# A change to a kernel

A Trainium2 kernel in raw Bass. Each change is traced through the code before it is run; then its result is given, and at the end why.

## The inputs

From the reference program:

~~~python
kernel_name = 'mk_conv_seq_d2_conv_nhwc512_r2_66afb5'
~~~

The reference program's inputs, by name, type and shape:

~~~text
x: float32 [2, 32, 32, 256]
L0_conv_gamma: float32 [256]
L0_conv_beta: float32 [256]
L0_conv_wq: float32 [256, 256]
L0_conv_bq: float32 [256]
L0_conv_wk: float32 [256, 256]
L0_conv_bk: float32 [256]
L0_conv_wv: float32 [256, 256]
L0_conv_bv: float32 [256]
L0_conv_wp: float32 [256, 256]
L0_conv_bp: float32 [256]
L1_conv_gn_gamma: float32 [256]
L1_conv_gn_beta: float32 [256]
L1_conv_wq: float32 [256, 256]
L1_conv_bq: float32 [256]
L1_conv_wk: float32 [256, 256]
L1_conv_bk: float32 [256]
L1_conv_wv: float32 [256, 256]
L1_conv_bv: float32 [256]
L1_conv_wo: float32 [256, 256]
L1_conv_bo: float32 [256]
~~~

## The kernel

This version passes the check below. Parts that the changes do not touch are left out, as marked.

~~~python
from contextlib import ExitStack
import concourse.bass as bass
from concourse import mybir
F32 = mybir.dt.float32
F32R = mybir.dt.float32r
ALU = mybir.AluOpType
ACT = mybir.ActivationFunctionType
AX_X = mybir.AxisListType.X
P = 128
GROUPS = 32
EPS = (1e-5, 1e-6)
BANK = 512
VECTORS = ("gamma", "beta", "bv", "bq", "bk", "bp")
WIDE = VECTORS[3:]
def two_attention_layers(nc, x, layers, vectors, out):
    IMAGES, N, C = x.shape
    LAYERS = len(layers)
    UNITS = IMAGES * LAYERS
    KC = C // P
    NB = N // P
    HALVES = N // BANK
    CHUNKS = UNITS * HALVES
    QB = BANK // P
    PER_GROUP = C // GROUPS
    WX = C + 2
    VX = 2 * C + 2
    SCALE = C ** -0.5
    NV = len(VECTORS)
    NR = NB // 2
    TQ = KC * HALVES
    RING = 4
    TILES = 12
    assert C == 256 and N == 1024 and IMAGES == 2 and LAYERS == 2
    x_rows = x.rearrange("b (p k) c -> b p k c", k=NB)
    vectors_of_layer = vectors.rearrange("(a l v) c -> a l v c", a=1, v=NV)
    out_rows = out.rearrange("b (p k) c -> b p k c", k=NB)
    def tile_of(c, kb):
        return (c * NB + kb) % TILES
    ring_order = [("t", 0, h, k) for h in range(HALVES) for k in range(KC)]
# ... lines 40 to 53 left out
    with ExitStack() as ctx:
        def sb(name, shape, dt=F32, stack=ctx):
            return stack.enter_context(nc.sbuf_tensor(name, shape, dt))
        def ps(name):
            return ctx.enter_context(nc.psum_tensor(name, [P, BANK], F32))
        def sem(name):
            return ctx.enter_context(nc.semaphore(name))
# ... lines 61 to 64 left out
        vec_cols = sb("vec_cols", [P, KC, LAYERS * NV])
# ... lines 66 to 69 left out
        U0, D0, NATT = 0, KC, KC + 1
        att = sb("att", [P, LAYERS, NATT])
        eps = sb("eps", [P, LAYERS])
        out_bias = sb("out_bias", [P, LAYERS, C])
        xraw = sb("xraw", [P, KC, N])
# ... lines 75 to 78 left out
        V = [sb(f"V{i}", [P, NB, VX], F32R) for i in range(2)]
        w_row = sb("w_row", [P, NB])
        R = sb("R", [P, BANK])
# ... lines 82 to 84 left out
        S = sb("S", [P, TILES, BANK])
        row_inv = sb("row_inv", [P, 2])
        bn = sb("bn", [P, KC, NR, 6])
# ... lines 88 to 97 left out
        gain = sb("gain", [P, KC])
        gain_mean = sb("gain_mean", [P, KC])
        shift = sb("shift", [P, KC])
        with ExitStack() as early:
            w_raw = {(l, k): sb(f"w_{k}{l}", [P, KC, C], stack=early)
                     for l in range(LAYERS) for k in ("wq", "wk", "wv", "wp")}
            vec_rows = sb("vec_rows", [LAYERS * NV, C], stack=early)
            wide = sb("wide", [P, LAYERS, len(WIDE), C], stack=early)
            wqT = sb("wqT", [P, LAYERS, KC, C], stack=early)
            wkT_bk = sb("wkT_bk", [P, LAYERS, KC, C + 1], stack=early)
            wvT = sb("wvT", [P, LAYERS, KC, C], stack=early)
            products = sb("products", [P, LAYERS, NATT, C], stack=early)
        P_hi = sb("P_hi", [P, TILES, BANK], F32R)
        P_lo = sb("P_lo", [P, TILES, BANK], F32R)
        ring = [ps(f"ring{i}") for i in range(RING)]
        O = [ps(f"O{i}") for i in range(2)]
        X = ps("X")
        Z = ps("Z")
        def bank_of(*tile):
            return ring[ring_place[tile] % RING]
        def output_bank(c, j):
            return bank_of("O", c, j) if ("O", c, j) in ring_place else O[j % 2]
        ld_x = [[sem(f"ld_x{b}_{r}") for r in range(NR)] for b in range(IMAGES)]
        ld_w = {(l, k): sem(f"ld_{k}{l}") for l in range(LAYERS) for k in ("wq", "wk", "wv", "wp")}
        ld_vec = sem("ld_vec")
        ld_wide = [sem(f"ld_wide{l}") for l in range(LAYERS)]
        stored = sem("stored")
        po_const = sem("po_const")
        po_bk = sem("po_bk")
# ... lines 127 to 134 left out
        pe_xT = sem("pe_xT")
# ... lines 136 to 144 left out
        ac_A = sem("ac_A")
        ac_Wx = sem("ac_Wx")
        ac_xT = sem("ac_xT")
        ac_xh = sem("ac_xh")
        ac_t = sem("ac_t")
        ac_V = sem("ac_V")
        ac_S = sem("ac_S")
# ... lines 152 to 155 left out
        dv_A = sem("dv_A")
        dv_Wx = sem("dv_Wx")
        dv_ob = sem("dv_ob")
        dv_att = sem("dv_att")
        dv_bn = sem("dv_bn")
        dv_stat = sem("dv_stat")
        dv_xn = sem("dv_xn")
# ... lines 163 to 171 left out
        AGGR, DEV, DEV2, VARC, VARE, R0SQ, RERR, RSTD, GAIN, GMUL, SHIFT = range(1, 12)
        STAT = SHIFT
        def count_R(c, kb):
            return c * (NB - 1) + kb
        block = ctx.enter_context(nc.Block())
        @block.sync
        def _(sp):
            def load_image(b):
                for r in range(NR):
                    sp.dma_start(xnat[:, b, 2 * r:2 * r + 2, :], x_rows[b, :, 2 * r:2 * r + 2, :]
                                 ).then_inc(ld_x[b][r], 16)
            def load_weights(l, names):
                for name in names:
                    sp.dma_start(w_raw[l, name][:], layers[l][name].rearrange("(k p) d -> p k d", p=P)
                                 ).then_inc(ld_w[l, name], 16)
            def load_wide(l):
                at = VECTORS.index(WIDE[0])
                sp.dma_start(wide[:, l], vectors_of_layer[:, l, at:at + len(WIDE), :].to_broadcast([P, len(WIDE), C])
                             ).then_inc(ld_wide[l], 16)
            load_image(0)
            load_weights(0, ("wq", "wk"))
            load_wide(0)
            load_weights(0, ("wv", "wp"))
            load_weights(1, ("wq", "wk", "wv", "wp"))
            load_wide(1)
            load_image(1)
            for u in range(UNITS - IMAGES, UNITS):
                for i in range(NB):
                    sp.wait_ge(dv_O, u * NB + i + 1)
                    sp.dma_start(out_rows[u % IMAGES, :, i, :], xnat[:, u % IMAGES, i, :]).then_inc(stored, 16)
            sp.wait_ge(stored, 16 * IMAGES * NB)
        @block.gpsimd
        def _(pool):
# ... lines 205 to 217 left out
            def power(v):
                pool.wait_ge(dv_stat, v * STAT + VARE)
                nc.gpsimd.tensor_tensor(r0[:], var_e[:], minus_half[:], ALU.pow).then_inc(po_r0, 1)
            def residual(u, i):
                pool.wait_ge(pe_xT, u * NR + i // 2 + 1)
                rows = xnat[:, u % IMAGES, i, :]
                nc.gpsimd.tensor_tensor(rows, rows, out_bias[:, u // IMAGES, :], ALU.add).then_inc(po_resid, 1)
            def p_low(c, kb):
                pool.wait_ge(ac_P, c * NB + kb + 1)
                tile = tile_of(c, kb)
                nc.gpsimd.tensor_tensor(P_lo[:, tile, :], S[:, tile, :], P_hi[:, tile, :].bitcast(F32), ALU.subtract
                                        ).then_inc(po_P, 1)
# ... lines 230 to 232 left out
                nc.gpsimd.tensor_copy(wkT_bk[:, l, :, C], vec_cols[:, :, l * NV + VECTORS.index("bk")]
                                      ).then_inc(po_bk, 1)
            power(0)
            pool.wait_ge(dv_ob, 1)
            for u in range(UNITS):
                for i in range(NB):
# ... lines 239 to 248 left out
        def _(act):
            act.dma_start(vec_rows[:], vectors).then_inc(ld_vec, 16)
            def raw_rows(v, r, bank):
                act.wait_ge(pe_xT, v * NR + r + 1)
                if v:
                    act.wait_ge(dv_xl, v * TQ)
                nc.scalar.copy(xraw[:, :, 2 * r * P:2 * (r + 1) * P], bank[:, :].rearrange("p (k n) -> p k n", k=KC)
                               ).then_inc(ac_xT, 1)
            def weight_transposed(l, n):
                bank, dst = ((O[0], wqT[:, l]), (O[1], wkT_bk[:, l, :, 0:C]), (X, wvT[:, l]))[n]
                act.wait_ge(pe_wT, 3 * l + n + 1)
                nc.scalar.copy(dst, bank[:, :].rearrange("p (k c) -> p k c", k=KC)).then_inc(ac_wT, 1)
            def A_high(l, k):
                bank = (ring if l == 0 else O)[k]
                act.wait_ge(pe_A, KC * l + k + 1)
                nc.scalar.activation(A_hi[:, l, k, :], bank[:, 0:C], ACT.Identity, scale=SCALE)
                nc.scalar.activation(Wx_hi[:, l, k, C:C + 1], bank[:, C:C + 1], ACT.Identity, scale=SCALE
                                     ).then_inc(ac_A, 1)
            def Wx_high(l, k):
                bank = ring[2 + k][:, 0:C] if l == 0 else X[:, k * C:(k + 1) * C]
                act.wait_ge(pe_Wx, KC * l + (k + 1 if l == 0 else KC))
                nc.scalar.copy(Wx_hi[:, l, k, 0:C], bank).then_inc(ac_Wx, 1)
            def xn_high(v, q):
                h, k = divmod(q, KC)
                if v:
                    act.wait_ge(pe_S, v * 2 * NB)
                act.wait_ge(dv_xn, v * TQ + q + 1)
                cols = slice(h * BANK, (h + 1) * BANK)
                nc.scalar.copy(xn_hi[:, k, cols], xraw[:, k, cols]).then_inc(ac_xh, 1)
            for r in range(NR):
                raw_rows(0, r, ring[r])
# ... lines 280 to 291 left out
            xn_high(0, 3)
            def t_high(u, h, k):
                act.wait_ge(pe_t, u * TQ + h * KC + k + 1)
                nc.scalar.activation(t_hi[:, k, h * BANK:(h + 1) * BANK], bank_of("t", u, h, k)[:], ACT.Identity,
                                     bias=att[:, u // IMAGES, U0 + k:U0 + k + 1]).then_inc(ac_t, 1)
            def v_high(u, m):
                if u >= 2:
                    act.wait_ge(pe_O, 2 * (u - 1) * QB)
                act.wait_ge(pe_V, u * NB + m + 1)
                nc.scalar.copy(V[u % 2][:, m, 0:C], bank_of("V", u, m)[:, 0:C]).then_inc(ac_V, 1)
            def score_copy(c, kb):
                if c * NB + kb >= TILES:
                    act.wait_ge(po_P, c * NB + kb - TILES + 1)
                act.wait_ge(pe_S, c * NB + kb + 1)
                nc.scalar.copy(S[:, tile_of(c, kb), :], bank_of("S", c, kb)[:]).then_inc(ac_S, 1)
            def exponentials(c, kb):
                if c * NB + kb >= TILES:
                    act.wait_ge(pe_O, ((c * NB + kb - TILES) // NB + 1) * QB)
                act.wait_ge(dv_D, c * NB + kb + 1)
                tile = tile_of(c, kb)
                nc.scalar.activation(P_hi[:, tile, :], S[:, tile, :], ACT.Exp)
                nc.scalar.activation(S[:, tile, :], S[:, tile, :], ACT.Exp).then_inc(ac_P, 1)
            for k in range(KC):
                t_high(0, 0, k)
            for k in range(KC):
                A_high(1, k)
            for k in range(KC):
                t_high(0, 1, k)
            for k in range(KC):
                Wx_high(1, k)
            for kb in range(NB):
# ... lines 323 to 328 left out
                score_copy(1, kb)
                if kb:
                    exponentials(0, kb - 1)
            for q in range(TQ):
                xn_high(1, q)
            exponentials(0, NB - 1)
            exponentials(1, 0)
            for k in range(KC):
                t_high(1, 0, k)
            for kb in range(1, 4):
                exponentials(1, kb)
            for u in range(1, UNITS):
                before, first, second = 2 * u - 1, 2 * u, 2 * u + 1
                more = u < UNITS - 1
# ... lines 343 to 378 left out
        def _(dve):
# ... lines 380 to 383 left out
            for l in range(LAYERS):
                nc.vector.memset(eps[:, l:l + 1], EPS[l])
                for wx in (Wx_hi, Wx_lo):
                    last = nc.vector.memset(wx[:, l, :, C + 1:WX].bitcast(F32), 0.0)
            last.then_inc(dv_const, 1)
            dve.wait_ge(dv_const, 1)
            def statistics_of(v, r):
                dve.wait_ge(ac_xT, v * NR + r + 1)
                for k in range(KC):
                    last = nc.vector.bn_stats(bn[:, k, r, :], xraw[:, k, 2 * r * P:2 * (r + 1) * P])
                last.then_inc(dv_bn, 1)
            def A_low(l, k):
                bank = (ring if l == 0 else O)[k]
                dve.wait_ge(ac_A, KC * l + k + 1)
                nc.vector.scalar_tensor_tensor(A_lo[:, l, k, :], bank[:, 0:C], SCALE,
                                               A_hi[:, l, k, :].bitcast(F32), ALU.mult, ALU.subtract)
                nc.vector.scalar_tensor_tensor(Wx_lo[:, l, k, C:C + 1], bank[:, C:C + 1], SCALE,
                                               Wx_hi[:, l, k, C:C + 1].bitcast(F32), ALU.mult, ALU.subtract
                                               ).then_inc(dv_A, 1)
            def Wx_low(l, k):
                bank = ring[2 + k][:, 0:C] if l == 0 else X[:, k * C:(k + 1) * C]
                dve.wait_ge(ac_Wx, KC * l + (k + 1 if l == 0 else KC))
                nc.vector.tensor_tensor(Wx_lo[:, l, k, 0:C], bank, Wx_hi[:, l, k, 0:C].bitcast(F32), ALU.subtract
                                        ).then_inc(dv_Wx, 1)
            def attention_vector(l, n):
                bq, bk = (wide[:, l, WIDE.index(name), :] for name in ("bq", "bk"))
                dve.wait_ge(ld_wide[l], 16)
                nc.vector.tensor_tensor_reduce(out=products[:, l, n, :], in0=w_raw[l, "wk"][:, n, :] if n < KC else bk,
                                               in1=bq, scale=SCALE, scalar=0.0, op0=ALU.mult, op1=ALU.add,
                                               accum_out=att[:, l, n:n + 1]).then_inc(dv_att, 1)
            def output_bias(l):
                dve.wait_ge(ld_wide[l], 16)
                dve.wait_ge(pe_ob, LAYERS)
                nc.vector.tensor_tensor(out_bias[:, l, :], Z[:, l * C:(l + 1) * C], wide[:, l, WIDE.index("bp"), :],
                                        ALU.add).then_inc(dv_ob, 1)
            def channel_statistics(v):
                dve.wait_ge(dv_bn, v * NR + NR)
                for k in range(KC):
                    last = nc.vector.bn_aggr(mv[:, k, :], bn[:, k, :, :].rearrange("p b s -> p (b s)"))
                last.then_inc(dv_stat, 1)
            def group_deviation(v):
                at = v * STAT
                dve.wait_ge(pe_gm, v + 1)
                nc.vector.tensor_copy(gmean[:], Z[:, 0:KC])
                dve.wait_ge(dv_stat, at + AGGR)
                nc.vector.tensor_tensor(dev[:], mv[:, :, 0], Z[:, 0:KC], ALU.subtract).then_inc(dv_stat, 1)
                dve.wait_ge(dv_stat, at + DEV)
                nc.vector.tensor_tensor(dev2[:], dev[:], dev[:], ALU.mult).then_inc(dv_stat, 1)
                dve.wait_ge(dv_stat, at + DEV2)
                nc.vector.tensor_tensor(var_c[:], dev2[:], mv[:, :, 1], ALU.add).then_inc(dv_stat, 1)
            def variance(v):
                dve.wait_ge(pe_gv, v + 1)
                nc.vector.tensor_scalar(var_e[:], Z[:, 0:KC], eps[:, v // IMAGES:v // IMAGES + 1], None, ALU.add
                                        ).then_inc(dv_stat, 1)
            def affine_map(v):
                at = v * STAT
                gamma, beta = (vec_cols[:, :, (v // IMAGES) * NV + n] for n in range(2))
                dve.wait_ge(po_r0, v + 1)
                nc.vector.tensor_tensor(r0sq[:], r0[:], r0[:], ALU.mult).then_inc(dv_stat, 1)
                dve.wait_ge(dv_stat, at + R0SQ)
                nc.vector.scalar_tensor_tensor(r_err[:], r0sq[:], -0.5, var_e[:], ALU.mult, ALU.mult
                                               ).then_inc(dv_stat, 1)
                dve.wait_ge(dv_stat, at + RERR)
                nc.vector.scalar_tensor_tensor(rstd[:], r_err[:], 1.5, r0[:], ALU.add, ALU.mult).then_inc(dv_stat, 1)
                dve.wait_ge(dv_stat, at + RSTD)
                nc.vector.tensor_tensor(gain[:], rstd[:], gamma, ALU.mult).then_inc(dv_stat, 1)
                dve.wait_ge(dv_stat, at + GAIN)
                nc.vector.tensor_tensor(gain_mean[:], gain[:], gmean[:], ALU.mult).then_inc(dv_stat, 1)
                dve.wait_ge(dv_stat, at + GMUL)
                nc.vector.tensor_tensor(shift[:], beta, gain_mean[:], ALU.subtract).then_inc(dv_stat, 1)
            def normalise(v, quarters=range(TQ)):
                dve.wait_ge(dv_stat, v * STAT + SHIFT)
                for q in quarters:
                    h, k = divmod(q, KC)
                    cols = slice(h * BANK, (h + 1) * BANK)
                    nc.vector.tensor_scalar(xraw[:, k, cols], xraw[:, k, cols], gain[:, k:k + 1], shift[:, k:k + 1],
                                            ALU.mult, ALU.add).then_inc(dv_xn, 1)
            def xn_low(v, q):
                h, k = divmod(q, KC)
                cols = slice(h * BANK, (h + 1) * BANK)
                dve.wait_ge(ac_xh, v * TQ + q + 1)
                nc.vector.tensor_tensor(xn_lo[:, k, cols], xraw[:, k, cols], xn_hi[:, k, cols].bitcast(F32),
                                        ALU.subtract).then_inc(dv_xl, 1)
# ... lines 467 to 470 left out
                statistics_of(0, r)
            channel_statistics(0)
            group_deviation(0)
            attention_vector(0, 0)
            variance(0)
            A_low(0, 0)
            A_low(0, 1)
            affine_map(0)
            normalise(0, range(0, 2))
            xn_low(0, 0)
            xn_low(0, 1)
            attention_vector(0, 1)
            normalise(0, range(2, 4))
            for k in range(KC):
                Wx_low(0, k)
            xn_low(0, 2)
            xn_low(0, 3)
            attention_vector(0, 2)
            def t_low(u, h, k):
                dve.wait_ge(ac_t, u * TQ + h * KC + k + 1)
                cols = slice(h * BANK, (h + 1) * BANK)
                nc.vector.scalar_tensor_tensor(t_lo[:, k, cols], bank_of("t", u, h, k)[:],
                                               att[:, u // IMAGES, U0 + k:U0 + k + 1],
                                               t_hi[:, k, cols].bitcast(F32), ALU.add, ALU.subtract).then_inc(dv_t, 1)
            def v_low(u, m):
                bank = bank_of("V", u, m)
                dve.wait_ge(ac_V, u * NB + m + 1)
                nc.vector.tensor_tensor(V[u % 2][:, m, C + 2:VX], bank[:, 0:C], V[u % 2][:, m, 0:C].bitcast(F32),
                                        ALU.subtract)
                nc.vector.tensor_scalar(w_row[:, m:m + 1], bank[:, C:C + 1], att[:, u // IMAGES, D0:D0 + 1], None,
                                        ALU.add).then_inc(dv_V, 1)
            def running_max(c, kb):
                dve.wait_ge(ac_S, c * NB + kb + 1)
                if kb > 1:
                    dve.wait_ge(dv_R, count_R(c, kb - 1))
                earlier = R[:] if kb > 1 else S[:, tile_of(c, 0), :]
                nc.vector.tensor_tensor(R[:], bank_of("S", c, kb)[:], earlier, ALU.max).then_inc(dv_R, 1)
            def query_shift(c):
                dve.wait_ge(pe_R, c + 1)
                nc.vector.tensor_reduce(neg_max[:], X[:, :].rearrange("p (j n) -> p j n", j=QB), AX_X, ALU.max,
                                        negate=True).then_inc(dv_max, 1)
                dve.wait_ge(dv_V, c // 2 * NB + (c % 2 + 1) * QB)
                w = w_row[:, (c % 2) * QB:(c % 2 + 1) * QB]
                dve.wait_ge(dv_max, c + 1)
                nc.vector.tensor_tensor(neg_less[:], neg_max[:], w, ALU.subtract).then_inc(dv_shift, 1)
                dve.wait_ge(dv_shift, 2 * c + 1)
                nc.vector.tensor_tensor(neg_shift[:], neg_less[:], w, ALU.add).then_inc(dv_shift, 1)
            def shifted(c, kb):
                dve.wait_ge(pe_M, c + 1)
                tile = S[:, tile_of(c, kb), :]
                nc.vector.tensor_tensor(tile, X[:], tile, ALU.add).then_inc(dv_D, 1)
            def output(c, j):
                n, bank = c * QB + j, output_bank(c, j)
                inv = row_inv[:, n % 2:n % 2 + 1]
                dve.wait_ge(pe_O, n + 1)
                nc.vector.reciprocal(inv, bank[:, C:C + 1]).then_inc(dv_inv, 1)
                dve.wait_ge(po_resid, n + 1)
                dve.wait_ge(dv_inv, n + 1)
                rows = xnat[:, (c // 2) % IMAGES, (c % 2) * QB + j, :]
                nc.vector.scalar_tensor_tensor(rows, bank[:, 0:C], inv, rows, ALU.mult, ALU.add).then_inc(dv_O, 1)
            for k in range(KC):
                t_low(0, 0, k)
            for k in range(KC):
                A_low(1, k)
            for k in range(KC):
                t_low(0, 1, k)
            for k in range(KC):
                Wx_low(1, k)
            for l in range(LAYERS):
                output_bias(l)
            for n in range(NATT):
                attention_vector(1, n)
            for kb in range(1, NB):
                running_max(0, kb)
                if kb <= NR:
# ... lines 546 to 558 left out
            for kb in range(1, NB):
                running_max(1, kb)
                if kb < NB - 1:
                    shifted(0, kb + 1)
                if kb == 3:
                    normalise(1)
            query_shift(1)
            for q in range(TQ):
                xn_low(1, q)
            for kb in range(3):
                shifted(1, kb)
            for k in range(KC):
                t_low(1, 0, k)
            for j in range(QB):
                output(0, j)
            for kb in range(3, 6):
                shifted(1, kb)
            for u in range(1, UNITS):
                before, first, second = 2 * u - 1, 2 * u, 2 * u + 1
# ... lines 578 to 602 left out
                for kb in range(1, NB):
# ... lines 604 to 606 left out
                        if more:
                            statistics_of(u + 1, 3)
                            channel_statistics(u + 1)
                    if more and kb == 4:
                        group_deviation(u + 1)
                    if more and kb == 6:
                        variance(u + 1)
                if more:
                    affine_map(u + 1)
# ... lines 616 to 642 left out
        def _(pe):
            def transpose_weight(l, n):
                name, bank = (("wq", O[0]), ("wk", O[1]), ("wv", X))[n]
                pe.wait_ge(ld_w[l, name], 16)
                if l:
                    pe.wait_ge(ac_wT, n + 1)
                elif name == "wv":
                    pe.wait_ge(dv_vec, 1)
                for kd in range(KC):
                    for kc in range(KC):
                        last = nc.tensor.transpose(bank[:, kd * C + kc * P:kd * C + (kc + 1) * P],
                                                   w_raw[l, name][:, kc, kd * P:(kd + 1) * P], ident[:])
                last.then_inc(pe_wT, 1)
            def A_product(l, mc):
                bank = (ring if l == 0 else O)[mc]
                pe.wait_ge(ac_wT, 3 * l + 2)
                pe.wait_ge(po_bk, l + 1)
                for kd in range(KC):
                    last = nc.tensor.matmul(bank[:, 0:C + 1], wqT[:, l, kd, mc * P:(mc + 1) * P],
                                            wkT_bk[:, l, kd, :], start=(kd == 0), stop=(kd == KC - 1))
                last.then_inc(pe_A, 1)
            def Wx_product(l, mc):
                pe.wait_ge(ac_wT, 3 * l + 3)
                pe.wait_ge(ld_w[l, "wp"], 16)
                bank = ring[2 + mc][:, 0:C] if l == 0 else X[:, mc * C:(mc + 1) * C]
                for kd in range(KC):
                    last = nc.tensor.matmul(bank, wvT[:, l, kd, mc * P:(mc + 1) * P],
                                            w_raw[l, "wp"][:, kd, :], start=(kd == 0), stop=(kd == KC - 1))
                last.then_inc(pe_Wx, 1)
            def output_bias(l):
                pe.wait_ge(ld_w[l, "wp"], 16)
                r = l * NV + VECTORS.index("bv")
                for kd in range(KC):
                    last = nc.tensor.matmul(Z[:, l * C:(l + 1) * C], vec_cols[:, kd, r:r + 1].to_broadcast([P, P]),
                                            w_raw[l, "wp"][:, kd, :], start=(kd == 0), stop=(kd == KC - 1))
                last.then_inc(pe_ob, 1)
            def transpose_rows(bank, v, r):
                for k in range(KC):
                    for i in range(2):
                        last = nc.tensor.transpose(bank[:, (2 * k + i) * P:(2 * k + i + 1) * P],
                                                   xnat[:, v % IMAGES, 2 * r + i, k * P:(k + 1) * P], ident[:])
                last.then_inc(pe_xT, 1)
            def mean_of_groups(v):
                pe.wait_ge(ac_xT, v * NR + NR)
                pe.wait_ge(dv_stat, v * STAT + AGGR)
                nc.tensor.matmul(Z[:, 0:KC], group_mean[:], mv[:, :, 0], start=True, stop=True).then_inc(pe_gm, 1)
            def variance_of_groups(v):
                pe.wait_ge(dv_stat, v * STAT + VARC)
                nc.tensor.matmul(Z[:, 0:KC], group_mean[:], var_c[:], start=True, stop=True).then_inc(pe_gv, 1)
            def keep_running(n):
                for _ in range(n):
                    nc.tensor.matmul(Z[:, 0:P], R[:, 0:P], R[:, 0:P], start=True, stop=True)
            pe.wait_ge(dv_ones, 1)
            keep_running(8)
            pe.wait_ge(po_const, 5)
            for r in range(NR):
                pe.wait_ge(ld_x[0][r], 16)
                transpose_rows(ring[r], 0, r)
                if r == 0:
                    pe.wait_ge(ld_vec, 16)
                    for k in range(KC):
                        last = nc.tensor.transpose(X[:, k * LAYERS * NV:(k + 1) * LAYERS * NV],
                                                   vec_rows[:, k * P:(k + 1) * P], ident[0:LAYERS * NV, 0:LAYERS * NV])
                    last.then_inc(pe_vec, 1)
                if r < NR - 1:
                    keep_running(2)
            transpose_weight(0, 0)
            transpose_weight(0, 1)
            transpose_weight(0, 2)
            mean_of_groups(0)
            A_product(0, 0)
            variance_of_groups(0)
            A_product(0, 1)
            transpose_weight(1, 0)
            transpose_weight(1, 1)
            for mc in range(KC):
                Wx_product(0, mc)
            for mc in range(KC):
                A_product(1, mc)
            def wait_for_bank(*tile):
                n = ring_place[tile] - RING
                if n < 0:
                    return
                kind, *at = ring_order[n]
                if kind == "t":
                    pe.wait_ge(dv_t, at[0] * TQ + at[1] * KC + at[2] + 1)
                elif kind == "V":
                    pe.wait_ge(dv_V, at[0] * NB + at[1] + 1)
                elif kind == "O":
                    pe.wait_ge(dv_O, at[0] * QB + at[1] + 1)
                elif at[1] == 0:
                    pe.wait_ge(ac_S, at[0] * NB + 1)
                else:
                    pe.wait_ge(dv_R, count_R(*at))
            def t_product(u, h, k):
                l = u // IMAGES
                if k == 0:
                    pe.wait_ge(dv_xl, u * TQ + (h + 1) * KC)
                if u == 0:
                    if h == 0:
                        pe.wait_ge(dv_A, KC)
                    else:
                        pe.wait_ge(dv_Wx, KC)
                wait_for_bank("t", u, h, k)
                bank = bank_of("t", u, h, k)
                cols = slice(h * BANK, (h + 1) * BANK)
                mine = slice(k * P, (k + 1) * P)
                for kc in range(KC):
                    nc.tensor.matmul(bank[:], A_lo[:, l, kc, mine], xn_hi[:, kc, cols], start=(kc == 0), stop=False)
                    nc.tensor.matmul(bank[:], A_hi[:, l, kc, mine], xn_lo[:, kc, cols], start=False, stop=False)
                    last = nc.tensor.matmul(bank[:], A_hi[:, l, kc, mine], xn_hi[:, kc, cols],
                                            start=False, stop=(kc == KC - 1))
                last.then_inc(pe_t, 1)
            def values(u, m):
                l = u // IMAGES
                wait_for_bank("V", u, m)
                pe.wait_ge(dv_xl, u * TQ + (m // QB + 1) * KC)
                bank = bank_of("V", u, m)[:, 0:WX]
                rows = slice(m * P, (m + 1) * P)
                for kc in range(KC):
                    nc.tensor.matmul(bank, xn_lo[:, kc, rows], Wx_hi[:, l, kc, :], start=(kc == 0), stop=False)
                    nc.tensor.matmul(bank, xn_hi[:, kc, rows], Wx_lo[:, l, kc, :], start=False, stop=False)
                    last = nc.tensor.matmul(bank, xn_hi[:, kc, rows], Wx_hi[:, l, kc, :],
                                            start=False, stop=(kc == KC - 1))
                last.then_inc(pe_V, 1)
            def scores(c, kb):
                u, h = divmod(c, 2)
                pe.wait_ge(dv_t, u * TQ + (h + 1) * KC)
                wait_for_bank("S", c, kb)
                bank = bank_of("S", c, kb)
                keys = slice(kb * P, (kb + 1) * P)
                cols = slice(h * BANK, (h + 1) * BANK)
                for kc in range(KC):
                    nc.tensor.matmul(bank[:], xn_lo[:, kc, keys], t_hi[:, kc, cols], start=(kc == 0), stop=False)
                    nc.tensor.matmul(bank[:], xn_hi[:, kc, keys], t_lo[:, kc, cols], start=False, stop=False)
                    last = nc.tensor.matmul(bank[:], xn_hi[:, kc, keys], t_hi[:, kc, cols],
                                            start=False, stop=(kc == KC - 1))
                last.then_inc(pe_S, 1)
            def next_rows(v, r):
                if r == 0:
                    pe.wait_ge(dv_stat, (v - 1) * STAT + VARE)
                    pe.wait_ge(dv_ob, LAYERS)
                else:
                    pe.wait_ge(ac_xT, v * NR + r)
                if v < IMAGES:
                    pe.wait_ge(ld_x[v][r], 16)
                else:
                    pe.wait_ge(dv_O, (v - IMAGES) * NB + 2 * r + 2)
                transpose_rows(Z, v, r)
            def maxima_by_query(c):
                pe.wait_ge(dv_R, count_R(c, NB - 1))
                if c:
                    pe.wait_ge(dv_D, c * NB)
                else:
                    pe.wait_ge(dv_Wx, LAYERS * KC)
                for j in range(QB):
                    last = nc.tensor.transpose(X[:, j * P:(j + 1) * P], R[:, j * P:(j + 1) * P], ident[:])
                last.then_inc(pe_R, 1)
            def shift_to_all(c):
                pe.wait_ge(dv_shift, 2 * c + 2)
                for j in range(QB):
                    last = nc.tensor.transpose(X[:, j * P:(j + 1) * P], neg_shift[:, j:j + 1].to_broadcast([P, P]),
                                               ident[:])
                last.then_inc(pe_M, 1)
            def attend(c, j, kb):
                v, tile, mine = V[(c // 2) % 2], tile_of(c, kb), slice(j * P, (j + 1) * P)
                bank = output_bank(c, j)
                nc.tensor.matmul(bank[:, 0:C + 2], P_hi[:, tile, mine], v[:, kb, 0:C + 2], start=(kb == 0), stop=False)
                nc.tensor.matmul(bank[:, 0:C], P_hi[:, tile, mine], v[:, kb, C + 2:VX], start=False, stop=False)
                last = nc.tensor.matmul(bank[:, 0:C + 2], P_lo[:, tile, mine], v[:, kb, 0:C + 2],
                                        start=False, stop=(kb == NB - 1))
                if kb == NB - 1:
                    last.then_inc(pe_O, 1)
            def wait_for_output_bank(c, j):
                if ("O", c, j) in ring_place:
                    wait_for_bank("O", c, j)
                elif c:
                    pe.wait_ge(dv_O, c * QB + j - 1)
                else:
                    pe.wait_ge(dv_A, LAYERS * KC)
            def attention(c, following, before_third, before_last):
                pe.wait_ge(po_P, (c + 1) * NB)
                for j in range(QB):
                    wait_for_output_bank(c, j)
                    for kb in range(NB):
                        attend(c, j, kb)
                    if j == 0:
                        maxima_by_query(following)
                    if j == 1:
                        shift_to_all(following)
                        before_third()
                    if j == 2:
                        before_last()
            def attention_by_keys(c, kb):
                pe.wait_ge(po_P, c * NB + kb + 1)
                for j in range(QB):
                    if kb == 0:
                        wait_for_output_bank(c, j)
                    attend(c, j, kb)
            for k in range(KC):
                t_product(0, 0, k)
            transpose_weight(1, 2)
            pe.wait_ge(dv_stat, VARE)
            for l in range(LAYERS):
                output_bias(l)
            for k in range(KC):
                t_product(0, 1, k)
            for mc in range(KC):
                Wx_product(1, mc)
            for kb in range(NB):
                scores(0, kb)
# ... lines 854 to 856 left out
                    mean_of_groups(1)
            for m in range(NB):
                values(0, m)
                if m == 3:
                    maxima_by_query(0)
                    variance_of_groups(1)
                if m == 6:
                    shift_to_all(0)
            for kb in range(NB):
                scores(1, kb)
            for kb in range(NB):
                attention_by_keys(0, kb)
                if kb == 1:
                    maxima_by_query(1)
                if kb == 3:
                    shift_to_all(1)
                if kb == 6:
                    for k in range(KC):
                        t_product(1, 0, k)
            for u in range(1, UNITS):
                before, first, second = 2 * u - 1, 2 * u, 2 * u + 1
                more = u < UNITS - 1
                def second_half():
                    for k in range(KC):
                        t_product(u, 1, k)
                def third_rows():
                    if more:
                        next_rows(u + 1, 2)
                def next_first_half():
                    if more:
                        for k in range(KC):
                            t_product(u + 1, 0, k)
# ... lines 889 to 895 left out
                for kb in range(NB):
                    scores(second, kb)
                    if kb == 0 and more:
                        next_rows(u + 1, 3)
                    if more and kb == 3:
                        mean_of_groups(u + 1)
                    if more and kb == 5:
                        variance_of_groups(u + 1)
                attention(first, second, lambda: None, next_first_half)
            for kb in range(NB):
# ... lines 906 to 911 left out
def kernel(**inputs):
# ... lines 913 to 918 left out
    def dram(name, a):
        a = _np.ascontiguousarray(a)
        arrays[f"in_{name}"] = a
        return nc.dram_tensor(f"in_{name}", a.shape, _mybir.dt.from_np(a.dtype), kind="ExternalInput").ap()
# ... lines 923 to 925 left out
    out = nc.dram_tensor("out_0", inputs["x"].shape, _mybir.dt.float32, kind="ExternalOutput").ap()
# ... lines 927 to 931 left out
~~~

## The check

Each version is built for the chip and then run in the instruction-level simulator with its race detector on. The run must end, and the outputs must be finite and agree with the reference within bounds. A version can fail by a data race, a semaphore race, a deadlock, NaN or inf, wrong values, a read of memory that it has not written, or a refusal by the build. The simulator fills memory that was never written with NaN and refuses most reads of bytes that still belong to an earlier tile.

## Change 1, to the kernel above

~~~diff
--- before.py
+++ after.py
@@ -11,7 +11,6 @@
 EPS = (1e-5, 1e-6)
 BANK = 512
 VECTORS = ("gamma", "beta", "bv", "bq", "bk", "bp")
-WIDE = VECTORS[3:]
 def two_attention_layers(nc, x, layers, vectors, out):
     IMAGES, N, C = x.shape
     LAYERS = len(layers)
@@ -31,9 +30,9 @@
     RING = 4
     TILES = 12
     assert C == 256 and N == 1024 and IMAGES == 2 and LAYERS == 2
-    x_rows = x.rearrange("b (p k) c -> b p k c", k=NB)
+    x_rows = x.rearrange("b (k p) c -> b p k c", k=NB)
     vectors_of_layer = vectors.rearrange("(a l v) c -> a l v c", a=1, v=NV)
-    out_rows = out.rearrange("b (p k) c -> b p k c", k=NB)
+    out_rows = out.rearrange("b (k p) c -> b p k c", k=NB)
     def tile_of(c, kb):
         return (c * NB + kb) % TILES
     ring_order = [("t", 0, h, k) for h in range(HALVES) for k in range(KC)]
@@ -102,11 +101,10 @@
             w_raw = {(l, k): sb(f"w_{k}{l}", [P, KC, C], stack=early)
                      for l in range(LAYERS) for k in ("wq", "wk", "wv", "wp")}
             vec_rows = sb("vec_rows", [LAYERS * NV, C], stack=early)
-            wide = sb("wide", [P, LAYERS, len(WIDE), C], stack=early)
+            bp_rows = sb("bp_rows", [P, LAYERS, C], stack=early)
             wqT = sb("wqT", [P, LAYERS, KC, C], stack=early)
             wkT_bk = sb("wkT_bk", [P, LAYERS, KC, C + 1], stack=early)
             wvT = sb("wvT", [P, LAYERS, KC, C], stack=early)
-            products = sb("products", [P, LAYERS, NATT, C], stack=early)
         P_hi = sb("P_hi", [P, TILES, BANK], F32R)
         P_lo = sb("P_lo", [P, TILES, BANK], F32R)
         ring = [ps(f"ring{i}") for i in range(RING)]
@@ -120,7 +118,7 @@
         ld_x = [[sem(f"ld_x{b}_{r}") for r in range(NR)] for b in range(IMAGES)]
         ld_w = {(l, k): sem(f"ld_{k}{l}") for l in range(LAYERS) for k in ("wq", "wk", "wv", "wp")}
         ld_vec = sem("ld_vec")
-        ld_wide = [sem(f"ld_wide{l}") for l in range(LAYERS)]
+        ld_bp = sem("ld_bp")
         stored = sem("stored")
         po_const = sem("po_const")
         po_bk = sem("po_bk")
@@ -145,6 +143,7 @@
         ac_A = sem("ac_A")
         ac_Wx = sem("ac_Wx")
         ac_xT = sem("ac_xT")
+        ac_xn = sem("ac_xn")
         ac_xh = sem("ac_xh")
         ac_t = sem("ac_t")
         ac_V = sem("ac_V")
@@ -156,7 +155,6 @@
         dv_A = sem("dv_A")
         dv_Wx = sem("dv_Wx")
         dv_ob = sem("dv_ob")
-        dv_att = sem("dv_att")
         dv_bn = sem("dv_bn")
         dv_stat = sem("dv_stat")
         dv_xn = sem("dv_xn")
@@ -184,16 +182,12 @@
                 for name in names:
                     sp.dma_start(w_raw[l, name][:], layers[l][name].rearrange("(k p) d -> p k d", p=P)
                                  ).then_inc(ld_w[l, name], 16)
-            def load_wide(l):
-                at = VECTORS.index(WIDE[0])
-                sp.dma_start(wide[:, l], vectors_of_layer[:, l, at:at + len(WIDE), :].to_broadcast([P, len(WIDE), C])
-                             ).then_inc(ld_wide[l], 16)
             load_image(0)
-            load_weights(0, ("wq", "wk"))
-            load_wide(0)
-            load_weights(0, ("wv", "wp"))
+            load_weights(0, ("wq", "wk", "wv", "wp"))
             load_weights(1, ("wq", "wk", "wv", "wp"))
-            load_wide(1)
+            for l in range(LAYERS):
+                sp.dma_start(bp_rows[:, l], vectors_of_layer[:, l, VECTORS.index("bp"), :].to_broadcast([P, C])
+                             ).then_inc(ld_bp, 16)
             load_image(1)
             for u in range(UNITS - IMAGES, UNITS):
                 for i in range(NB):
@@ -262,17 +256,28 @@
                 bank = (ring if l == 0 else O)[k]
                 act.wait_ge(pe_A, KC * l + k + 1)
                 nc.scalar.activation(A_hi[:, l, k, :], bank[:, 0:C], ACT.Identity, scale=SCALE)
+                cols = 1 if k < KC - 1 else 2
+                nc.scalar.activation(att[:, l, k:k + cols], bank[:, C + 1:C + 1 + cols], ACT.Identity, scale=SCALE)
                 nc.scalar.activation(Wx_hi[:, l, k, C:C + 1], bank[:, C:C + 1], ACT.Identity, scale=SCALE
                                      ).then_inc(ac_A, 1)
             def Wx_high(l, k):
                 bank = ring[2 + k][:, 0:C] if l == 0 else X[:, k * C:(k + 1) * C]
                 act.wait_ge(pe_Wx, KC * l + (k + 1 if l == 0 else KC))
                 nc.scalar.copy(Wx_hi[:, l, k, 0:C], bank).then_inc(ac_Wx, 1)
+            def normalise(v, q):
+                h, k = divmod(q, KC)
+                act.wait_ge(dv_stat, v * STAT + SHIFT)
+                cols = slice(h * BANK, (h + 1) * BANK)
+                nc.scalar.activation(xraw[:, k, cols], xraw[:, k, cols], ACT.Identity, bias=shift[:, k:k + 1],
+                                     scale=gain[:, k:k + 1]).then_inc(ac_xn, 1)
             def xn_high(v, q):
                 h, k = divmod(q, KC)
                 if v:
                     act.wait_ge(pe_S, v * 2 * NB)
-                act.wait_ge(dv_xn, v * TQ + q + 1)
+                if v == 1:
+                    act.wait_ge(ac_xn, q + 1)
+                else:
+                    act.wait_ge(dv_xn, (v - (v > 1)) * TQ + q + 1)
                 cols = slice(h * BANK, (h + 1) * BANK)
                 nc.scalar.copy(xn_hi[:, k, cols], xraw[:, k, cols]).then_inc(ac_xh, 1)
             for r in range(NR):
@@ -311,12 +316,11 @@
                 tile = tile_of(c, kb)
                 nc.scalar.activation(P_hi[:, tile, :], S[:, tile, :], ACT.Exp)
                 nc.scalar.activation(S[:, tile, :], S[:, tile, :], ACT.Exp).then_inc(ac_P, 1)
-            for k in range(KC):
-                t_high(0, 0, k)
+            for h in range(HALVES):
+                for k in range(KC):
+                    t_high(0, h, k)
             for k in range(KC):
                 A_high(1, k)
-            for k in range(KC):
-                t_high(0, 1, k)
             for k in range(KC):
                 Wx_high(1, k)
             for kb in range(NB):
@@ -329,14 +333,18 @@
                 score_copy(1, kb)
                 if kb:
                     exponentials(0, kb - 1)
+            exponentials(0, NB - 1)
             for q in range(TQ):
-                xn_high(1, q)
-            exponentials(0, NB - 1)
-            exponentials(1, 0)
-            for k in range(KC):
-                t_high(1, 0, k)
+                normalise(1, q)
+                if q:
+                    xn_high(1, q - 1)
+                if q == 2:
+                    exponentials(1, 0)
+            xn_high(1, TQ - 1)
             for kb in range(1, 4):
                 exponentials(1, kb)
+            for k in range(KC):
+                t_high(1, 0, k)
             for u in range(1, UNITS):
                 before, first, second = 2 * u - 1, 2 * u, 2 * u + 1
                 more = u < UNITS - 1
@@ -388,9 +396,13 @@
             last.then_inc(dv_const, 1)
             dve.wait_ge(dv_const, 1)
             def statistics_of(v, r):
-                dve.wait_ge(ac_xT, v * NR + r + 1)
+                if v:
+                    dve.wait_ge(ac_xT, v * NR + r + 1)
+                else:
+                    dve.wait_ge(pe_xT, r + 1)
                 for k in range(KC):
-                    last = nc.vector.bn_stats(bn[:, k, r, :], xraw[:, k, 2 * r * P:2 * (r + 1) * P])
+                    rows = xraw[:, k, 2 * r * P:2 * (r + 1) * P] if v else ring[r][:, 2 * k * P:2 * (k + 1) * P]
+                    last = nc.vector.bn_stats(bn[:, k, r, :], rows)
                 last.then_inc(dv_bn, 1)
             def A_low(l, k):
                 bank = (ring if l == 0 else O)[k]
@@ -405,17 +417,11 @@
                 dve.wait_ge(ac_Wx, KC * l + (k + 1 if l == 0 else KC))
                 nc.vector.tensor_tensor(Wx_lo[:, l, k, 0:C], bank, Wx_hi[:, l, k, 0:C].bitcast(F32), ALU.subtract
                                         ).then_inc(dv_Wx, 1)
-            def attention_vector(l, n):
-                bq, bk = (wide[:, l, WIDE.index(name), :] for name in ("bq", "bk"))
-                dve.wait_ge(ld_wide[l], 16)
-                nc.vector.tensor_tensor_reduce(out=products[:, l, n, :], in0=w_raw[l, "wk"][:, n, :] if n < KC else bk,
-                                               in1=bq, scale=SCALE, scalar=0.0, op0=ALU.mult, op1=ALU.add,
-                                               accum_out=att[:, l, n:n + 1]).then_inc(dv_att, 1)
             def output_bias(l):
-                dve.wait_ge(ld_wide[l], 16)
+                dve.wait_ge(ld_bp, LAYERS * 16)
                 dve.wait_ge(pe_ob, LAYERS)
-                nc.vector.tensor_tensor(out_bias[:, l, :], Z[:, l * C:(l + 1) * C], wide[:, l, WIDE.index("bp"), :],
-                                        ALU.add).then_inc(dv_ob, 1)
+                nc.vector.tensor_tensor(out_bias[:, l, :], Z[:, l * C:(l + 1) * C], bp_rows[:, l, :], ALU.add
+                                        ).then_inc(dv_ob, 1)
             def channel_statistics(v):
                 dve.wait_ge(dv_bn, v * NR + NR)
                 for k in range(KC):
@@ -471,21 +477,18 @@
                 statistics_of(0, r)
             channel_statistics(0)
             group_deviation(0)
-            attention_vector(0, 0)
             variance(0)
-            A_low(0, 0)
-            A_low(0, 1)
             affine_map(0)
             normalise(0, range(0, 2))
+            A_low(0, 0)
             xn_low(0, 0)
+            A_low(0, 1)
             xn_low(0, 1)
-            attention_vector(0, 1)
             normalise(0, range(2, 4))
             for k in range(KC):
                 Wx_low(0, k)
             xn_low(0, 2)
             xn_low(0, 3)
-            attention_vector(0, 2)
             def t_low(u, h, k):
                 dve.wait_ge(ac_t, u * TQ + h * KC + k + 1)
                 cols = slice(h * BANK, (h + 1) * BANK)
@@ -530,16 +533,14 @@
                 nc.vector.scalar_tensor_tensor(rows, bank[:, 0:C], inv, rows, ALU.mult, ALU.add).then_inc(dv_O, 1)
             for k in range(KC):
                 t_low(0, 0, k)
-            for k in range(KC):
-                A_low(1, k)
-            for k in range(KC):
-                t_low(0, 1, k)
-            for k in range(KC):
-                Wx_low(1, k)
             for l in range(LAYERS):
                 output_bias(l)
-            for n in range(NATT):
-                attention_vector(1, n)
+            for k in range(KC):
+                t_low(0, 1, k)
+            for k in range(KC):
+                A_low(1, k)
+            for k in range(KC):
+                Wx_low(1, k)
             for kb in range(1, NB):
                 running_max(0, kb)
                 if kb <= NR:
@@ -560,18 +561,20 @@
                 running_max(1, kb)
                 if kb < NB - 1:
                     shifted(0, kb + 1)
-                if kb == 3:
-                    normalise(1)
             query_shift(1)
-            for q in range(TQ):
+            for q in range(2):
                 xn_low(1, q)
-            for kb in range(3):
+            for kb in range(2):
                 shifted(1, kb)
-            for k in range(KC):
-                t_low(1, 0, k)
+            for q in range(2, TQ):
+                xn_low(1, q)
+            for kb in range(2, 4):
+                shifted(1, kb)
             for j in range(QB):
                 output(0, j)
-            for kb in range(3, 6):
+                if j in (1, 3):
+                    t_low(1, 0, j // 2)
+            for kb in range(4, 6):
                 shifted(1, kb)
             for u in range(1, UNITS):
                 before, first, second = 2 * u - 1, 2 * u, 2 * u + 1
@@ -607,9 +610,9 @@
                         if more:
                             statistics_of(u + 1, 3)
                             channel_statistics(u + 1)
-                    if more and kb == 4:
+                    if more and kb == 5:
                         group_deviation(u + 1)
-                    if more and kb == 6:
+                    if more and kb == 7:
                         variance(u + 1)
                 if more:
                     affine_map(u + 1)
@@ -658,8 +661,16 @@
                 pe.wait_ge(ac_wT, 3 * l + 2)
                 pe.wait_ge(po_bk, l + 1)
                 for kd in range(KC):
-                    last = nc.tensor.matmul(bank[:, 0:C + 1], wqT[:, l, kd, mc * P:(mc + 1) * P],
-                                            wkT_bk[:, l, kd, :], start=(kd == 0), stop=(kd == KC - 1))
+                    nc.tensor.matmul(bank[:, 0:C + 1], wqT[:, l, kd, mc * P:(mc + 1) * P],
+                                     wkT_bk[:, l, kd, :], start=(kd == 0), stop=(kd == KC - 1))
+                bq = l * NV + VECTORS.index("bq")
+                for kd in range(KC):
+                    last = nc.tensor.matmul(bank[:, C + 1:C + 2], wkT_bk[:, l, kd, mc * P:(mc + 1) * P],
+                                            vec_cols[:, kd, bq:bq + 1], start=(kd == 0), stop=(kd == KC - 1))
+                if mc == KC - 1:
+                    for kd in range(KC):
+                        last = nc.tensor.matmul(bank[:, C + 2:C + 3], wkT_bk[:, l, kd, C:C + 1].to_broadcast([P, P]),
+                                                vec_cols[:, kd, bq:bq + 1], start=(kd == 0), stop=(kd == KC - 1))
                 last.then_inc(pe_A, 1)
             def Wx_product(l, mc):
                 pe.wait_ge(ac_wT, 3 * l + 3)
@@ -693,7 +704,7 @@
                 for _ in range(n):
                     nc.tensor.matmul(Z[:, 0:P], R[:, 0:P], R[:, 0:P], start=True, stop=True)
             pe.wait_ge(dv_ones, 1)
-            keep_running(8)
+            keep_running(4)
             pe.wait_ge(po_const, 5)
             for r in range(NR):
                 pe.wait_ge(ld_x[0][r], 16)
@@ -704,21 +715,19 @@
                         last = nc.tensor.transpose(X[:, k * LAYERS * NV:(k + 1) * LAYERS * NV],
                                                    vec_rows[:, k * P:(k + 1) * P], ident[0:LAYERS * NV, 0:LAYERS * NV])
                     last.then_inc(pe_vec, 1)
-                if r < NR - 1:
-                    keep_running(2)
             transpose_weight(0, 0)
+            keep_running(1)
             transpose_weight(0, 1)
+            mean_of_groups(0)
             transpose_weight(0, 2)
-            mean_of_groups(0)
+            variance_of_groups(0)
             A_product(0, 0)
-            variance_of_groups(0)
             A_product(0, 1)
             transpose_weight(1, 0)
             transpose_weight(1, 1)
             for mc in range(KC):
                 Wx_product(0, mc)
-            for mc in range(KC):
-                A_product(1, mc)
+            transpose_weight(1, 2)
             def wait_for_bank(*tile):
                 n = ring_place[tile] - RING
                 if n < 0:
@@ -841,12 +850,13 @@
                     attend(c, j, kb)
             for k in range(KC):
                 t_product(0, 0, k)
-            transpose_weight(1, 2)
             pe.wait_ge(dv_stat, VARE)
             for l in range(LAYERS):
                 output_bias(l)
             for k in range(KC):
                 t_product(0, 1, k)
+            for mc in range(KC):
+                A_product(1, mc)
             for mc in range(KC):
                 Wx_product(1, mc)
             for kb in range(NB):
@@ -857,10 +867,10 @@
                     mean_of_groups(1)
             for m in range(NB):
                 values(0, m)
-                if m == 3:
+                if m == 2:
                     maxima_by_query(0)
                     variance_of_groups(1)
-                if m == 6:
+                if m == 5:
                     shift_to_all(0)
             for kb in range(NB):
                 scores(1, kb)
@@ -870,9 +880,8 @@
                     maxima_by_query(1)
                 if kb == 3:
                     shift_to_all(1)
-                if kb == 6:
-                    for k in range(KC):
-                        t_product(1, 0, k)
+            for k in range(KC):
+                t_product(1, 0, k)
             for u in range(1, UNITS):
                 before, first, second = 2 * u - 1, 2 * u, 2 * u + 1
                 more = u < UNITS - 1
@@ -897,9 +906,9 @@
                     scores(second, kb)
                     if kb == 0 and more:
                         next_rows(u + 1, 3)
-                    if more and kb == 3:
+                    if more and kb == 4:
                         mean_of_groups(u + 1)
-                    if more and kb == 5:
+                    if more and kb == 6:
                         variance_of_groups(u + 1)
                 attention(first, second, lambda: None, next_first_half)
             for kb in range(NB):
~~~

### Trace

1. The hunks in diff order.
- `WIDE` goes. `x_rows` and `out_rows` use `(k p)` instead of `(p k)`.
- `wide` and `products` give way to `bp_rows` [P, 2, 256]. `ld_wide` becomes `ld_bp`, `ac_xn` is added, and `dv_att` is removed.
- Sync queue: the wide loads are replaced by two `bp` loads.
- ACT: `A_high` fills `att`; new `normalise`; `xn_high` has new counts; t_high, A_high, exponentials and xn_high are reordered.
- DVE: image 0 statistics read `ring[r]`; `attention_vector` is removed; A_low, output_bias, t_low, shifted and xn_low are reordered; late group statistics come one kb later.
- PE: `A_product` gains columns C+1 and C+2; fewer `keep_running`; moves of mean, variance, `transpose_weight(1, 2)`, `A_product(1)`, maxima, shift and `t_product(1, 0)`.

2. Layout. Token k*128+p now sits in `xnat[p, b, k]`. Transposes, residual and store use the same k, so tokens enter and leave in one consistent order. Attention and group statistics do not depend on which permutation it is. Values are unaffected.

3. `bp` loads. `vectors_of_layer[:, l, 5, :]` is [1, C], broadcast to [P, C], and `bp_rows[:, l]` is [P, C]. Both DMAs raise `ld_bp`; the only wait is `LAYERS * 16` = 32, which needs both complete. No partial count is waited on, so the sharing is harmless.

4. Overlay of the early tensors by `P_hi`/`P_lo`. The first `P_hi` write is `exponentials(0, 0)`, behind `dv_D >= 1`, behind `pe_M >= 1`. PE's `shift_to_all(0)` follows every weight product, including the moved `A_product(1)`. DVE reads `bp_rows` before any `shifted`. All early reads are finished.

5. `A_product`. Does the second start=True in one bank spoil columns 0:257? The Trainium skill's PSUM page says a starting matmul clears written bits over the bank, not data. The first group is already complete and nothing accumulates onto it later. For mc=1, column 257 closes before column 258 starts. The data survive.

6. Values of `att`. The stationary `wkT_bk[:, l, kd, mc*P:...]` has d on partitions and c on columns; moving bq is [P, 1]. The output at c is the sum over d of wk[c,d]*bq[d], which is what `w_raw wk * bq` gave. Column C+2 is bk·bq in every partition. `A_high` for k=0 copies one column to `att[:, l, 0:1]`; for k=1, `cols` is 2 and it copies 257:259 to `att[:, l, 1:3]`, so D0=2 receives bk·bq. SCALE is applied once. `vec_cols` is ready because PE has passed `dv_vec >= 1` in `transpose_weight(0, 2)`; column C waits on `po_bk`.

7. Who orders `att` before its first use as ACT bias? `t_high(0, 0, 0)` waits `pe_t >= 1`; that product waits `dv_A >= 2`; `A_low` waits `ac_A`, raised by the activation after the `att` one on ACT's FIFO. For layer 1, PE passes `dv_A >= 4` in `wait_for_output_bank(0, j)` long before `t(2, ...)`. No stale bias.

8. `statistics_of(0, r)` waits `pe_xT >= r+1` and reads `ring[r][:, 2kP:2(k+1)P]`, channel block k of both row tiles: the same numbers as `xraw`. Is the bank reused too early? `A_product(0, 0)` rewrites ring[0] after `mean_of_groups(0)`, which waits `dv_stat >= 1`, after `dv_bn >= 4`. ring[2] and ring[3] come later still. `normalise(0)` on DVE overwrites `xraw` without its own `ac_xT` wait, but `group_deviation` waits `pe_gm >= 1` and that matmul waits `ac_xT >= 4`. Both directions are ordered.

9. The same hunk lets ACT `raw_rows(0, r)` and DVE `bn_stats` read one bank together. The PSUM page says that even two reads collide on silicon. Would this check report it? In the passing kernel `Wx_low(1, 0)` waits `ac_Wx >= 3` while ACT goes directly to `Wx_high(1, 1)`, and both read bank X with nothing between them. That pair ran through the same check without a report. The bytes are only read, so no data race arises; a stricter bank rule for this pair remains the residual risk.

10. Start of PE. `transpose_weight(0, 0)` and `(0, 1)` fill O[0] and O[1]; `keep_running(1)` writes Z before the mean, and no one is reading Z. The mean needs ACT's copies (`ac_xT >= 4`) and the statistics. Variance waits `dv_stat >= 4`, after both DVE reads of Z. A_product(0) follows. DVE then runs variance, affine, normalise 0 and 1, and A_low(0,0), which waits `ac_A >= 1`. PE reaches that product without needing `A_low`. ACT's order there is left out (partly left out: kernel); the old DVE order needed A_high complete before normalise, and A_high needs nothing from normalise.

11. `transpose_weight(1, 2)` rewrites X after `ac_wT >= 3`, the ACT read of the earlier contents. Then PE does t(0,0), bias, t(0,1), A(1), Wx(1). DVE does t_low(0,0), output_bias, t_low(0,1), A_low(1), Wx_low(1), and ACT matches. Z is written for the bias after `dv_stat >= 5`. `A_product(1)` waits `ac_wT >= 5`, covering O[0] and O[1]. No cycle.

12. Maxima now after m=2 and shift after m=5. `query_shift(0)` needs `dv_V >= 4`; values 0 to 5 have been issued before the shift. DVE's placement of `group_deviation(1)` and `query_shift(0)` is left out (partly left out: kernel), so the interleaving is not settled by printed lines. Nothing printed contradicts it.

13. `normalise(1, q)` on ACT waits `dv_stat >= 22`. It rewrites `xraw` after all statistics; gain and shift are not rewritten until after DVE's `xn_low(1, q)`, which waits `ac_xh`. Counts in `xn_high`: v=1 uses `ac_xn` 1..4; v=2 waits 5..8 on `dv_xn`, v=3 waits 9..12. DVE gives 4 for image 0, then 8 and 12. They agree.

14. ACT and DVE order there. At q=2 ACT has issued xn_high(1,0) and (1,1), then `exponentials(1, 0)` waits `dv_D >= 9`. DVE passes `xn_low(1, 0..1)` on `ac_xh` 5 and 6, then `shifted(1, 0)` needs `pe_M >= 2`; PE reaches that after `po_P >= 4`, supplied by earlier exponentials. Then ACT does xn_high(1,2..3), serving DVE. `exponentials(1, 1..3)` need `dv_D` 10..12, all before `output(0, 0)`.

15. `t_low(1, 0, 0)` after `output(0, 1)` waits `ac_t >= 5`; `t_low(1, 0, 1)` comes after j=3. Could `t(1, 0, k)` wait for `dv_O` of a later output? The earlier DVE ran both t_low before every output, so the unchanged ring order cannot make t(1,0) depend on one. PE finishes all of attention 0 first, and that needs `po_P >= 8`, already fed.

16. Later loop: PE's mean follows scores kb=4, and DVE's deviation follows maximum 5. Variance follows scores 6 and needs VARC, raised at DVE kb=5; DVE variance follows maximum 7. Scores 7 wait for nothing later. It progresses.

17. Weighing. No fault is established. The riskiest new access is `bn_stats` on `ring[r]`; reuse is closed by `pe.wait_ge(dv_stat, v * STAT + AGGR)`. Residual doubts are the paired bank reads and the unseen DVE interleaving near m=2 and m=5. The forecast is that the version passes.

Verdict before the run: it passes the check (chance of passing: 79 in 100).

### Result

The version failed with a data race.

~~~text
PsumBankConflict: PSUM bank conflict (core 0): DVE READ(ring0) and the earlier Activation READ(ring0) both use PSUM bank 0, partitions 0-31, and nothing orders them: the earlier instruction is Activation instruction #2 and engine DVE is only synchronized with Activation instructions through #0.
Prior Instruction I-321 : ACT TensorCopy wait:S[pe_xT]>=1 out=[dt.float32@xraw_set:[[2048, 128], [1024, 2], [1, 256]]] in=[dt.float32@ring0_set:[[512, 128], [1, 512]]]  update:S[ac_xT]++1
Current Instruction I-1004 : DVE BNStats wait:S[pe_xT]>=1 out=[dt.float32@bn_set:[[48, 128], [1, 6]]] in=[dt.float32@ring0_set:[[512, 128], [1, 256]]] 
~~~

## Trying a fix

Step 9 saw this read pair but expected no report. The message sets BNStats I-1004, waiting only for pe_xT>=1, against ACT TensorCopy I-321, also pe_xT>=1; both read ring0. The changed `dve.wait_ge(pe_xT, r + 1)` removed the old order through ac_xT, and all four rounds have the slip. The step's precedent fails: for l == 1, `Wx_low` waits `KC * l + KC` = 4, after both ACT reads of X. A repair must order the two readers of each `ring[r]`. Restoring ac_xT in `statistics_of` would cure it too, but would put DVE behind ACT's copy again. The change lets the statistics depend on PE alone, so ACT should wait for `dv_bn >= r + 1`, raised by the last `bn_stats` of that round. The other printed readers of one bank already wait for each other.

~~~diff
--- before.py
+++ after.py
@@ -247,4 +247,6 @@
                 if v:
                     act.wait_ge(dv_xl, v * TQ)
+                else:
+                    act.wait_ge(dv_bn, r + 1)
                 nc.scalar.copy(xraw[:, :, 2 * r * P:2 * (r + 1) * P], bank[:, :].rearrange("p (k n) -> p k n", k=KC)
                                ).then_inc(ac_xT, 1)
~~~

Each image 0 copy now starts after both `bn_stats` of its round, so ACT and DVE never share `ring[r]`. Counts 1 to 4 match one increment per round. PE fills all four banks without waiting for ACT's copies, and printed DVE statistics need only `pe_xT`, so no cycle appears. The mean still waits for both `ac_xT` and `dv_stat`. Left-out DVE lines before the statistics, and a second fault in the large reordering, remain the risks. Chance of passing: 83 in 100.

The patched version passed the check.

The pass confirms that ordering the two readers of each `ring[r]` closes the reported conflict, with no second fault in the check; the patched version was not run on a chip. The patch cures the fault and keeps the statistics on PSUM, behind PE alone. It gives up the overlap of ACT's image 0 copy with `bn_stats` on the same rows, an overlap that the bank rule forbids. No other printed place needs the same mend.

## Why change 1 failed

The rule that decides is in the Trainium skill's PSUM page: two engines on one bank and quadrant must be ordered, reads against reads included. The page measured ScalarE reads with VectorE reads raising the error on every execute of overlapping streams, mostly with wrong data. A chip is therefore exposed to harm too. Before the change DVE took these statistics from `xraw` and did not read the bank for them.

The trace in hindsight. Step 9 found the exact pair and the bank rule, then dismissed them on a false precedent. It left the wait of `Wx_low(1, 0)` at 3, the value that the branch with `k + 1` would give for layer 1. The printed wait is `dve.wait_ge(ac_Wx, KC * l + (k + 1 if l == 0 else KC))`, and its other branch holds for layer 1. The passing kernel takes care to avoid this overlap. For l = 0 the bank is `ring[2 + k]`, one per k, so k + 1 suffices.

The step also argued that reads alone make no data race, but the check has a bank rule that covers reads. Step 17 then named `bn_stats` on `ring[r]` as the riskiest access but closed only its reuse by PE, with the `dv_stat` wait, which says nothing about ACT's copy. Evaluating that one expression would have turned the supposed precedent into evidence for the fault.

To carry over. When a change makes an engine read a PSUM bank that another engine also accesses in the same quadrant, look for waits that order the two accesses, directly or through a third engine, even if both only read, and evaluate any wait cited as a precedent with its real constants.
